# A change to a kernel

A Trainium2 kernel in raw Bass. Each change is traced through the code before it is run; then its result is given, and at the end why.

## The inputs

The reference program's inputs, by name, type and shape:

~~~text
L0_attn_x: float32 [8, 512, 128]
L0_attn_Wq: float32 [128, 128]
L0_attn_bq: float32 [128]
L0_attn_Wk: float32 [128, 128]
L0_attn_bk: float32 [128]
L0_attn_Wv: float32 [128, 128]
L0_attn_bv: float32 [128]
L0_attn_temperature: float32 [16, 1, 1]
L0_ffn_wqkv: float32 [2, 128, 1536]
L0_ffn_q_scale: float32 [2, 64]
L0_ffn_k_scale: float32 [2, 64]
L0_ffn_wo: float32 [2, 512, 128]
L0_ffn_ln_g: float32 [2, 128]
L0_ffn_ln_b: float32 [2, 128]
L0_ffn_w1: float32 [2, 128, 682]
L0_ffn_b1: float32 [2, 682]
L0_ffn_w2: float32 [2, 341, 128]
L0_ffn_b2: float32 [2, 128]
L0_c: float32 [8, 128]
L0_wmod: float32 [128, 768]
~~~

## The kernel

This version passes the check below. Parts that the changes do not touch are left out, as marked.

~~~python
from contextlib import ExitStack
import numpy as np
import concourse.bass as bass
from concourse import mybir
F32 = mybir.dt.float32
F32R = mybir.dt.float32r
BF16 = mybir.dt.bfloat16
ALU = mybir.AluOpType
ACT = mybir.ActivationFunctionType
AX = mybir.AxisListType
P = 128
B, T, D = 8, 512, 128
J = T // P
HA, DA = 16, 8
HQ = 4
L = 2
H, DH, W = 8, 64, 64
INNER = H * DH
PAIRS = H // 2
NW = T // W
HID = (D * 4 * 2) // 3
CH = [P, P, HID - 2 * P]
LN_EPS = 1e-5
NORM_MIN2 = 1e-24
SHIFT2 = 2.0 ** 20
MASKED = -3.0e38
EXP_LN = "natural_log_exp_and_others"
A_BANKS = 3
A_UNITS = [(hh, j, q) for hh in range(HQ) for j in range(J) for q in range(HQ)]
A_ORDER = [("xT", 0), ("xT", 1), "qT", "k", "v"] + A_UNITS
A_USE = {s: i for i, s in enumerate(A_ORDER)}
A_PER = len(A_ORDER) // A_BANKS
B_BANKS = 4
AT_UNITS = [(p, g) for p in range(PAIRS) for g in range(2)]
NU = len(AT_UNITS)
PT_LAG, AV_LAG = 2, 3
PR_SLOTS = 3
def b_order():
    out = [("x2T", 0), ("x2T", 1)]
    for l in range(L):
        for i in range(J):
            out += [("q", l, i), ("k", l, i)]
        for i in range(J):
            out += [("qT", l, i), ("kT", l, i)]
        out += [("v", l, i) for i in range(J)]
        for n in range(NU + AV_LAG):
            for name, lag in (("sim", 0), ("pT", PT_LAG), ("av", AV_LAG)):
                if 0 <= n - lag < NU:
                    out.append((name, l, n - lag))
        out += [("wo", l), ("tok", l), ("lnT", l)]
        for c in range(3):
            out += [("gate", l, c), ("up", l, c)]
        out.append(("w2", l))
    return out + [("yT", 0), ("yT", 1)]
UNITS_AFTER = {("enter",): 3}
for _l in range(L):
    UNITS_AFTER["norm", _l] = 4
    UNITS_AFTER.update({("heads", _l, i): 1 for i in range(J)})
    UNITS_AFTER.update({("v", _l, i): 1 for i in range(J)})
    UNITS_AFTER.update({("att", _l, n): 2 for n in range(7 + _l)})
    UNITS_AFTER["wo", _l] = 0 if _l else 2
    UNITS_AFTER["ln", _l] = 0 if _l else 3
    UNITS_AFTER["down", _l] = 0 if _l else 2
LEAD = 2
LAG = 3
def units_after(*place):
    names = list(UNITS_AFTER)
    if place not in UNITS_AFTER:
        return range(0)
    first = sum(UNITS_AFTER[n] for n in names[:names.index(place)])
    return range(first, first + UNITS_AFTER[place])
assert sum(UNITS_AFTER.values()) == len(A_UNITS)
B_ORDER = b_order()
B_USE = {s: i for i, s in enumerate(B_ORDER)}
assert len(A_ORDER) % A_BANKS == 0 and len(B_ORDER) % B_BANKS == 0
B_PER = len(B_ORDER) // B_BANKS
GROUPS = [(hh, j) for hh in range(HQ) for j in range(J)]
E_RING = 3
X_SLOTS = 3
N_W = 6
N_COLS = 2 + 3 * L + 6 * L + B
LN_CHAIN = 2 + 3
B_CHAIN = (LN_CHAIN + 3) * L
def build(nc, x, wmod, wqkv1, wqkv, wo, w1, w2, cols_in, rows_in_, rotary, out):
    with ExitStack() as ctx:
        def sb(name, shape, dt=F32):
            return ctx.enter_context(nc.sbuf_tensor(name, shape, dt))
        def sem(name):
            return ctx.enter_context(nc.semaphore(name))
        wqkv1_sb = sb("wqkv1_sb", [D, 3, D])
        wq_sb, wk_sb, wv_sb = (wqkv1_sb[:, n, :] for n in range(3))
        wqkv_sb = sb("wqkv_sb", [D, L, 3 * INNER])
        wo_sb = sb("wo_sb", [P, L, PAIRS, D])
        w1_sb = sb("w1_sb", [D, L, 2 * HID])
        w2_sb = sb("w2_sb", [P, L, 3, D])
        cols = sb("cols", [P, N_COLS])
        bq_col, temp_col = cols[:, 0:1], cols[:, 1:2]
        b2_col, lng_col, lnb_col = ([cols[:, 2 + n * L + l:3 + n * L + l] for l in range(L)] for n in range(3))
        b1_col = [[[cols[0:CH[k], n:n + 1] for k in range(3) for n in [2 + 3 * L + (l * 2 + a) * 3 + k]]
                   for a in range(2)] for l in range(L)]
        c_col = cols[:, N_COLS - B:N_COLS]
        rows = sb("rows", [P, 2 * D + 2 * L * DH])
        bk_bc, bv_bc = rows[:, 0:D], rows[:, D:2 * D]
        scale_bc = rows[:, 2 * D:].rearrange("p (w l d) -> p l w d", w=2, l=L)
        rot = sb("rot", [P, L, J, 2, 2, DH])
        gate_bc = sb("gate_bc", [P, 2, B, D])
        mod_col = sb("mod_col", [D, B, 4])
        cT = sb("cT", [D, 3, B])
        ident = sb("ident", [P, P])
        ident_h = sb("ident_h", [P, P], BF16)
        mask = sb("mask", [P, 8 * 2 * W], BF16)
        x_sb = sb("x_sb", [P, X_SLOTS, J, D])
        stats, mv = sb("stats", [P, J, 6]), sb("mv", [P, J, 2])
        stats1, mv1 = sb("stats1", [P, J, 6]), sb("mv1", [P, J, 2])
        var1, logs1, rstd1, tmp1 = (sb(n, [P, J]) for n in ("var1", "logs1", "rstd1", "tmp1"))
        var_e, logs, rstd0, tmp4 = (sb(n, [P, J]) for n in ("var_e", "logs", "rstd0", "tmp4"))
        qT = sb("qT", [D, J, P])
        hi, lo = sb("hi", [P, 2, J, D], F32R), sb("lo", [P, 2, J, D], F32R)
        k_rows = sb("k_rows", [P, HQ, HQ, T], F32R)
        v_rows = sb("v_rows", [P, HQ, T], F32R)
        neg_max = sb("neg_max", [P, len(A_UNITS)])
        z = sb("z", [P, len(A_UNITS)])
        rz = sb("rz", [P, len(A_UNITS)])
        E = sb("E", [P, E_RING, HQ, T])
        kf = E[:, 0, 0:2, :].rearrange("p n (j f) -> p n j f", j=J)
        hT = E[:, 0, 2, :].rearrange("p (j n) -> p j n", j=J)
        xn = E[:, 0, 3, :].rearrange("p (j f) -> p j f", j=J)
        qz = sb("qz", [P, HQ, J, HQ, 32])
        stats2, mv2 = sb("stats2", [P, J, 6]), sb("mv2", [P, J, 2])
        var2, logs2, rstd02, tmp2 = (sb(n, [P, J]) for n in ("var2", "logs2", "rstd02", "tmp2"))
        y = sb("y", [D, T])
        hs = sb("hs", [D, T])
        rot_work = sb("rot_work", [P, 4, INNER])
        xn2 = rot_work[:, 0].rearrange("p (j f) -> p j f", j=J)
        sq, sinp = rot_work[:, 0:2], rot_work[:, 2:4]
        pr = rot_work[:, 0:PR_SLOTS].rearrange("p s (w n) -> p s w n", w=4)
        work = sb("work", [P, 2 * J * INNER])
        qk = work[:, :].rearrange("p (i w n) -> p i w n", i=J, w=2)
        v_al = work[:, 0:J * INNER].rearrange("p (i n) -> p i n", i=J)
# ... lines 140 to 152 left out
        banks = [ctx.enter_context(nc.psum_tensor(f"bank{n}", [P, 512], F32)) for n in range(8)]
        O_BANK = banks[3]
        k_scr = nc.dram_tensor("k_scr", (HQ, HQ, 4, DA, T), F32)
        v_scr = nc.dram_tensor("v_scr", (HQ, HQ, 4, DA, T), F32)
# ... lines 157 to 196 left out
        def a_at(step):
            return A_USE[step] % A_BANKS, A_USE[step] // A_BANKS
        def b_at(step):
            return B_USE[step] % B_BANKS, B_USE[step] // B_BANKS
        credited = a_free + b_free + [rows_in, av_done, parts_out, o_read, stored, ss_ready, rot_sum]
        def passed(eng, s, n):
            eng.wait_ge(s, n + 1)
        def a_take(pe, b, step):
            k, n = a_at(step)
            passed(pe, a_free[k], b * A_PER + n)
            return banks[k], a_full[k]
        def a_see(eng, b, step):
            k, n = a_at(step)
            eng.wait_ge(a_full[k], b * A_PER + n + 1)
            return banks[k], a_free[k]
        def a_done(eng, b, step):
            k, n = a_at(step)
            passed(eng, a_free[k], b * A_PER + n + 1)
        def b_take(pe, b, step, *read):
            k, n = b_at(step)
            need = {k: n}
            for other in read:
                kk, m = b_at(other)
                need[kk] = max(need.get(kk, 0), m + 1)
            for kk, m in need.items():
                passed(pe, b_free[kk], b * B_PER + m)
            return banks[4 + k], b_full[k]
        def b_see(eng, b, step):
            k, n = b_at(step)
            eng.wait_ge(b_full[k], b * B_PER + n + 1)
            return banks[4 + k], b_free[k]
        def b_done(eng, b, *steps):
            need = {}
            for step in steps:
                k, n = b_at(step)
                need[k] = max(need.get(k, 0), n + 1)
            for k, n in need.items():
                passed(eng, b_free[k], b * B_PER + n)
        def stand(eng):
            eng.wait_ge(s_setup, 1)
        def y_done(eng, b, l, half):
            if half:
                b_done(eng, b, ("wo", l))
            elif l:
                b_done(eng, b, ("w2", l - 1))
            else:
                b_done(eng, b, ("x2T", 0), ("x2T", 1))
        block = ctx.enter_context(nc.Block())
        @block.sync
        def _(sp):
            def load(dst, src, s=s_w):
                sp.dma_start(dst, src).then_inc(s, 16)
# ... lines 249 to 260 left out
            def a_load(b):
                sp.dma_start(x_sb[:, b % X_SLOTS], x[b].rearrange("(p j) f -> p j f", j=J)).then_inc(x_loaded, 16)
            def a_parts(b):
                for n, (scr, parts) in enumerate(((k_scr, (hi, hi, lo, lo)), (v_scr, (hi, lo, hi, lo)))):
                    sp.wait_ge(parts_ready, b * 2 + n + 1)
                    for t, part in enumerate(parts):
                        sp.dma_start(scr[:, :, t].rearrange("q h d s -> (q h) d s"),
                                     part[:, n].rearrange("p j f -> p (j f)").bitcast(F32)).then_inc(parts_out, 16)
                passed(sp, parts_out, b * 16 * 8 + 16 * 8)
                for hh in range(HQ):
                    sp.dma_start(k_rows[32 * hh:32 * hh + 32, hh].bitcast(F32),
                                 k_scr[:, hh].rearrange("q t d s -> (t d) q s")).then_inc(rows_in, 16)
                sp.dma_start(v_rows[:].bitcast(F32), v_scr[:].rearrange("q h t d s -> (h t d) q s")).then_inc(rows_in, 16)
            def b_shift_v(b, l):
                b_done(sp, b, ("v", l, J - 1))
                sp.dma_start(v_sh[W:P, :, :], v_al[0:W, :, :]).then_inc(v_shifted, 16)
                sp.dma_start(v_sh[0:W, 1:J, :], v_al[W:P, 0:J - 1, :]).then_inc(v_shifted, 16)
            def b_store(b):
                sp.wait_ge(out_ready, b + 1)
                sp.dma_start(out[b].rearrange("(p j) f -> p j f", j=J), gated).then_inc(stored, 16)
            def batch(b, prep=None):
                if prep is not None:
                    stand(sp)
                    passed(sp, stored, 16 * b)
                    a_load(prep)
                for l in range(L):
                    b_shift_v(b, l)
                if prep is not None:
                    a_parts(prep)
                b_store(b)
            a_load(0)
# ... lines 292 to 301 left out
        def _(pool):
# ... lines 303 to 318 left out
            def b_rotary(b, l, n):
                i, w = divmod(n, 2)
                b_done(pool, b, ("qk"[w], l, i))
                pool.tensor_tensor(qk[:, i, w, :], qk[:, i, w, :], sinp[:, n % 2, :], ALU.add).then_inc(rot_sum, 1)
            def b_probs(b, l, u):
                pool.wait_ge(rz2_ready, (b * L + l) * NU + u + 1)
                pool.tensor_tensor(pr[:, u % PR_SLOTS], pr[:, u % PR_SLOTS],
                                   rz2[:, u, :].unsqueeze(2).broadcast_to([P, 4, 2 * W]),
                                   ALU.mult).then_inc(pr_ready, 1)
            with pool.Fori(0, B) as b:
                for l in range(L):
                    for n in range(2 * J):
                        b_rotary(b, l, n)
                    for u in range(NU):
                        b_probs(b, l, u)
        @block.scalar
        def _(act):
# ... lines 336 to 339 left out
            def a_rsqrt(b):
                act.wait_ge(a_var, b + 1)
                act.activation(logs[:], var_e[:], ACT.Ln).then_inc(a_log, 1)
                act.wait_ge(a_log, b + 1)
                act.activation(rstd0[:], logs[:], ACT.Exp, scale=-0.5).then_inc(a_rstd, 1)
            def a_modulate(b):
                for n in range(2):
                    stand(act)
                    bank, free = a_see(act, b, ("xT", n))
                    act.activation(hT[:, 2 * n:2 * n + 2], bank[:, 0:2 * P].rearrange("p (j n) -> p j n", j=2),
                                   ACT.Identity, scale=mod_col[:, b, 0:1], bias=mod_col[:, b, 1:2]).then_inc(free, 1)
            def a_queries(b):
                bank, free = a_see(act, b, "qT")
                act.activation(qT[:], bank[:].rearrange("p (j n) -> p j n", j=J), ACT.Identity,
                               bias=bq_col).then_inc(free, 1)
            def a_exp(b, n):
                g, q = divmod(n, HQ)
                bank, free = a_see(act, b, A_UNITS[n])
                act.wait_ge(max_ready, b * len(A_UNITS) + n + 1)
                if q == 0:
                    passed(act, av_done, b * len(GROUPS) + max(g - E_RING + 1, 0))
                act.activation(E[:, g % E_RING, q, :], bank[:], ACT.Exp, bias=neg_max[:, n:n + 1],
                               accum_out=z[:, n:n + 1]).then_inc(free, 1)
            def b_rsqrt(b, l):
                act.wait_ge(b_var, b * L + l + 1)
                act.activation(logs2[:], var2[:], ACT.Ln).then_inc(b_log, 1)
                act.wait_ge(b_log, b * L + l + 1)
                act.activation(rstd02[:], logs2[:], ACT.Exp, scale=-0.5).then_inc(b_rstd, 1)
            def b_enter_rsqrt(b):
                act.wait_ge(x2_var, b + 1)
                act.activation(logs1[:], var1[:], ACT.Ln).then_inc(x2_log, 1)
                act.wait_ge(x2_log, b + 1)
                act.activation(rstd1[:], logs1[:], ACT.Exp, scale=-0.5).then_inc(x2_rstd, 1)
            def b_enter(b):
                y_rows = y[:].rearrange("f (p j) -> f j p", j=J)
                for n in range(2):
                    stand(act)
                    bank, free = b_see(act, b, ("x2T", n))
                    act.activation(y_rows[:, 2 * n:2 * n + 2], bank[:, 0:2 * P].rearrange("p (j n) -> p j n", j=2),
                                   ACT.Identity, scale=mod_col[:, b, 2:3],
                                   bias=mod_col[:, b, 3:4]).then_inc(free, 1)
            def b_shift(b, l, half):
                y_done(act, b, l, half)
                act.activation(hs[0:W, :], y[0:W, :], ACT.Copy).then_inc(hs_low, 1)
            def b_square(b, l, n):
                i, w = divmod(n, 2)
                bank, _ = b_see(act, b, ("qk"[w], l, i))
                passed(act, ss_ready, (b * L + l) * 2 * J + max(n - 1, 0))
                act.activation(sq[:, n % 2], bank[:], ACT.Square).then_inc(sq_ready, 1)
            def b_norm(b, l):
                act.wait_ge(ss_all, b * L + l + 1)
                act.activation(nlog[:], ss[:], ACT.Ln).then_inc(ss_log, 1)
                act.wait_ge(ss_log, b * L + l + 1)
                act.activation(rn[:], nlog[:], ACT.Exp, scale=-0.5).then_inc(ss_rsqrt, 1)
            def b_heads(b, l, i):
                bank, _ = b_see(act, b, ("qT", l, i))
                act.activation(q_bd[0:W, :, 2 * i:2 * i + 2, 0, :],
                               bank[:].rearrange("p (c w t) -> p c w t", c=PAIRS, w=2)[0:W],
                               ACT.Copy).then_inc(q_low, 1)
                bank, free = b_see(act, b, ("kT", l, i))
                act.activation(kT[:, :, W + P * i:W + P * i + P], bank[:].rearrange("p (c t) -> p c t", c=PAIRS),
                               ACT.Copy).then_inc(free, 1)
            def b_values(b, l, i):
                bank, free = b_see(act, b, ("v", l, i))
                act.activation(v_al[:, i, :], bank[:], ACT.Copy).then_inc(free, 1)
            def b_exp(b, l, u):
                bank, free = b_see(act, b, ("sim", l, u))
                act.wait_ge(max2, (b * L + l) * NU + u + 1)
                if u >= PR_SLOTS:
                    b_see(act, b, ("pT", l, u - PR_SLOTS))
                for w in range(4):
                    last = act.activation(pr[:, u % PR_SLOTS, w, :], bank[:, 2 * W * w:2 * W * (w + 1)], ACT.Exp,
                                          bias=neg2[:, u, w:w + 1], accum_out=z2[:, u, w:w + 1])
                last.then_inc(free, 1)
            def b_probsT(b, l, u):
                bank, free = b_see(act, b, ("pT", l, u))
                if l == 0 and u == 0:
                    passed(act, stored, 16 * b)
                if u >= 2:
                    b_see(act, b, ("av", l, u - 2))
                act.activation(prT[:, u % 2], bank[:].rearrange("p (w n) -> p w n", w=4), ACT.Copy).then_inc(free, 1)
            def b_ln(b, l):
                bank, free = b_see(act, b, ("lnT", l))
                act.activation(h2T, bank[:], ACT.Identity, scale=lng_col[l], bias=lnb_col[l]).then_inc(free, 1)
            def b_gelu(b, l, k):
                bank, free = b_see(act, b, ("gate", l, k))
                if k == 2:
                    b_done(act, b, ("up", l, 0))
                act.activation(gel[k % 2][0:CH[k]], bank[0:CH[k]], ACT.Gelu,
                               bias=b1_col[l][1][k]).then_inc(free, 1)
            def a_units(b, *place):
                for n in units_after(*place) if b is not None else ():
                    a_exp(b, n)
            def batch(b, nxt=None, prep=None):
                act.preload_act_table_set(EXP_LN)
                b_enter(b)
                a_units(nxt, "enter")
                for l in range(L):
                    b_shift(b, l, 0)
                    for n in range(2 * J):
                        b_square(b, l, n)
                    a_units(nxt, "norm", l)
                    b_norm(b, l)
                    for i in range(J):
                        b_heads(b, l, i)
                        a_units(nxt, "heads", l, i)
                    for i in range(J):
                        b_values(b, l, i)
                        a_units(nxt, "v", l, i)
                    if l == L - 1 and prep is not None:
                        a_rsqrt(prep)
                    for u in range(NU + PT_LAG):
                        if u < NU:
                            b_exp(b, l, u)
                        if u >= PT_LAG:
                            b_probsT(b, l, u - PT_LAG)
                        a_units(nxt, "att", l, u)
                    a_units(nxt, "wo", l)
                    if l == L - 1 and prep is not None:
                        a_modulate(prep)
                    b_shift(b, l, 1)
                    if l == L - 1 and nxt is not None:
                        b_enter_rsqrt(nxt)
                    b_rsqrt(b, l)
                    if l == L - 1 and prep is not None:
                        a_queries(prep)
                    a_units(nxt, "ln", l)
                    b_ln(b, l)
                    for k in range(3):
                        b_gelu(b, l, k)
                    if l < L - 1:
                        act.preload_act_table_set(EXP_LN)
                    a_units(nxt, "down", l)
            act.preload_act_table_set(EXP_LN)
            a_rsqrt(0)
            a_modulate(0)
            a_queries(0)
            for n in range(len(A_UNITS)):
                a_exp(0, n)
            a_rsqrt(1)
            a_modulate(1)
            a_queries(1)
            b_enter_rsqrt(0)
            with act.Fori(0, B - 2) as b:
                batch(b, b + 1, b + 2)
            batch(B - 2, B - 1)
            batch(B - 1)
        @block.vector
        def _(dve):
            def chained(s, per):
                state = [0, 0]
                def start(b):
                    state[:] = [b * per, 0]
                def link(ins):
                    state[1] += 1
                    ins.then_inc(s, 1)
                    dve.wait_ge(s, state[0] + state[1])
                def end():
                    assert state[1] == per, state
                return start, link, end
            s_start, s_link, _ = chained(s_chain, 0)
            ln_start, ln_link, ln_end = chained(ln_chain, LN_CHAIN)
            split_start, split_link, split_end = chained(split_chain, 2)
            a_start, a_link, a_end = chained(a_chain, len(GROUPS))
            enter_start, enter_link, enter_end = chained(enter_chain, LN_CHAIN)
            b_start, b_link, b_end = chained(b_chain, B_CHAIN)
            for s in credited:
                dve.sem_inc(s, 1)
            s_start(0)
            s_link(dve.memset(qz[:], 0.0))
            s_link(dve.memset(q_bd[:], 0.0))
            s_link(dve.memset(kT[:, :, 0:W], 0.0))
            s_link(dve.memset(hs[W:P, 0:1], 0.0))
            dve.wait_ge(s_silexp, 1)
            s_link(dve.tensor_scalar(cT[:, 1, :], cT[:, 1, :], 1.0, None, ALU.add))
            s_link(dve.reciprocal(cT[:, 2, :], cT[:, 1, :]))
            dve.tensor_tensor(cT[:, 1, :], c_col, cT[:, 2, :], ALU.mult).then_inc(s_sil, 1)
            dve.wait_ge(s_mod, 1)
            m = banks[0][:, 0:4 * B].rearrange("p (m b) -> p m b", m=4)
            s_link(dve.tensor_scalar(mod_col[:, :, 0], m[:, 0], 1.0, None, ALU.add))
            s_link(dve.tensor_copy(mod_col[:, :, 1], m[:, 1]))
            s_link(dve.tensor_scalar(mod_col[:, :, 2], m[:, 2], 1.0, None, ALU.add))
            s_link(dve.tensor_copy(mod_col[:, :, 3], m[:, 3]))
            for n in range(4):
                s_link(dve.tensor_copy(gate_bc[:, :, 2 * n:2 * n + 2, :],
                                       banks[1 + n][:].rearrange("p (b g f) -> p g b f", b=2, g=2)))
            raw = gate_bc[:].rearrange("p g b f -> p (g b f)")
            sign, size = (E[:, n].rearrange("p q s -> p (q s)") for n in range(2))
            s_link(dve.tensor_scalar(sign, raw, 0.0, 2.0, ALU.is_ge, ALU.mult))
            s_link(dve.scalar_tensor_tensor(size, raw, -1.0, raw, ALU.mult, ALU.max))
            s_link(dve.tensor_scalar(size, size, 0.25, None, ALU.max))
            s_link(dve.scalar_tensor_tensor(raw, sign, -1.0, size, ALU.add, ALU.mult))
            dve.wait_ge(s_rot, 16 * L)
            dve.wait_ge(s_w, 16 * N_W)
            for l in range(L):
                for w in range(2):
# ... lines 536 to 543 left out
            dve.wait_ge(s_mask_both, 16)
            dve.tensor_scalar(bk_bc, bk_bc, temp_col, None, ALU.mult).then_inc(s_setup, 1)
            dve.wait_ge(s_setup, 1)
            def var_of(src, stats, mv, var, link, ready):
                for j in range(J):
                    last = dve.bn_stats(stats[:, j, :], src[:, j, :])
                link(last)
                dve.tensor_copy(var, ident[:, 0:J])
                for j in range(J):
                    last = dve.bn_aggr(mv[:, j, :], stats[:, j, :])
                link(last)
                dve.tensor_scalar(var, mv[:, :, 1], LN_EPS, None, ALU.add).then_inc(ready, 1)
            def newton(v, r, t, link):
                link(dve.scalar_tensor_tensor(t, v, -0.5, r, ALU.mult, ALU.mult))
                link(dve.tensor_tensor(t, t, r, ALU.mult))
                link(dve.scalar_tensor_tensor(r, t, 1.5, r, ALU.add, ALU.mult))
            def normalize(dst, src, mv, rstd):
                for j in range(J):
                    last = dve.tensor_scalar(dst[:, j, :], src[:, j, :], mv[:, j, 0:1], rstd[:, j:j + 1],
                                             ALU.subtract, ALU.mult)
                return last
            def a_var_of(b):
                ln_start(b)
                stand(dve)
                dve.wait_ge(x_loaded, 16 * b + 16)
                var_of(x_sb[:, b % X_SLOTS], stats, mv, var_e[:], ln_link, a_var)
            def a_normalize(b):
                dve.wait_ge(a_rstd, b + 1)
                newton(var_e[:], rstd0[:], tmp4[:], ln_link)
                normalize(xn, x_sb[:, b % X_SLOTS], mv, rstd0).then_inc(xn_ready, 1)
                ln_end()
            def a_split(b):
                split_start(b)
                for n, step in enumerate("kv"):
                    bank, free = a_see(dve, b, step)
                    src = bank[:].rearrange("p (j f) -> p j f", j=J)
                    if n == 0:
                        passed(dve, parts_out, b * 16 * 8)
                        dve.scalar_tensor_tensor(kf[:, n], src, temp_col,
                                                 bk_bc.unsqueeze(1).broadcast_to([P, J, D]),
                                                 ALU.mult, ALU.add).then_inc(free, 1)
                    else:
                        dve.tensor_tensor(kf[:, n], src, bv_bc.unsqueeze(1).broadcast_to([P, J, D]),
                                          ALU.add).then_inc(free, 1)
                    a_done(dve, b, step)
                    split_link(dve.tensor_copy(hi[:, n], kf[:, n]))
                    dve.tensor_tensor(lo[:, n], kf[:, n], hi[:, n].bitcast(F32), ALU.subtract).then_inc(parts_ready, 1)
                split_end()
            def a_max(b, n):
                bank, _ = a_see(dve, b, A_UNITS[n])
                dve.tensor_reduce(neg_max[:, n:n + 1], bank[:], AX.X, ALU.max, negate=True).then_inc(max_ready, 1)
            def a_weigh(b, g):
                hh, j = GROUPS[g]
                a_done(dve, b, A_UNITS[HQ * g + HQ - 1])
                a_link(dve.reciprocal(rz[:, HQ * g:HQ * g + HQ], z[:, HQ * g:HQ * g + HQ]))
                if g == 0:
                    a_done(dve, b, "qT")
                dve.tensor_tensor(qz[:, hh, j, :, DA * hh:DA * hh + DA],
                                  qT[:, j, :].rearrange("p (q h d) -> p q h d", q=HQ, h=HQ)[:, :, hh, :],
                                  rz[:, HQ * g:HQ * g + HQ].unsqueeze(2).broadcast_to([P, HQ, DA]),
                                  ALU.mult).then_inc(qz_ready, 1)
            def a_residual(b):
                passed(dve, av_done, b * len(GROUPS) + len(GROUPS))
                dve.tensor_tensor(xn, O_BANK[:].rearrange("p (j f) -> p j f", j=J),
                                  gate_bc[:, 0, b, :].unsqueeze(1).broadcast_to([P, J, D]),
                                  ALU.mult).then_inc(o_read, 1)
                passed(dve, o_read, b + 1)
                xb = x_sb[:, b % X_SLOTS]
                dve.tensor_tensor(xb, xb, xn, ALU.add).then_inc(x2_ready, 1)
                a_end()
            def b_enter_var(b):
                enter_start(b)
                stand(dve)
                dve.wait_ge(x2_ready, b + 1)
                var_of(x_sb[:, b % X_SLOTS], stats1, mv1, var1[:], enter_link, x2_var)
            def b_enter_normalize(b):
                dve.wait_ge(x2_rstd, b + 1)
                newton(var1[:], rstd1[:], tmp1[:], enter_link)
                normalize(xn2, x_sb[:, b % X_SLOTS], mv1, rstd1).then_inc(xn2_ready, 1)
                enter_end()
            def b_shift(b, l, half):
                y_done(dve, b, l, half)
                dve.tensor_copy(hs[W:P, 1:T], y[W:P, 0:T - 1]).then_inc(hs_up, 1)
# ... lines 627 to 641 left out
            def b_norm(b, l):
                passed(dve, ss_ready, (b * L + l + 1) * 2 * J)
                dve.tensor_scalar(ss[:], ss[:], NORM_MIN2, SHIFT2, ALU.max, ALU.mult).then_inc(ss_all, 1)
                dve.wait_ge(ss_rsqrt, b * L + l + 1)
                newton(ss[:], rn[:], nt[:], b_link)
                for i in range(J):
                    passed(dve, rot_sum, (b * L + l) * 2 * J + 2 * i + 2)
                    v = qk[:, i].rearrange("p w (h d) -> p (w h) d", h=H)
                    dve.tensor_tensor(v, v, rn[:, i].rearrange("p w h -> p (w h)").unsqueeze(2)
                                      .broadcast_to([P, 2 * H, DH]), ALU.mult).then_inc(qk_ready, 1)
            def b_heads(b, l, i):
                bank, free = b_see(dve, b, ("qT", l, i))
                dve.wait_ge(q_low, (b * L + l) * J + i + 1)
                dve.tensor_copy(q_bd[W:P, :, 2 * i:2 * i + 2, 1, :],
                                bank[:].rearrange("p (c w t) -> p c w t", c=PAIRS, w=2)[W:P]).then_inc(free, 1)
            def b_pad_v(b, l):
                b_see(dve, b, ("v", l, 0))
                dve.memset(v_sh[0:W, 0, :], 0.0).then_inc(v_pad, 1)
            def b_max(b, l, u):
                bank, _ = b_see(dve, b, ("sim", l, u))
                dve.tensor_reduce(neg2[:, u, :], bank[:].rearrange("p (w n) -> p w n", w=4), AX.X, ALU.max,
                                  negate=True).then_inc(max2, 1)
            def b_sums(b, l, u):
                b_done(dve, b, ("sim", l, u))
                dve.reciprocal(rz2[:, u, :], z2[:, u, :]).then_inc(rz2_ready, 1)
            def b_heads_out(b, l, u):
                p, g = AT_UNITS[u]
                bank, free = b_see(dve, b, ("av", l, u))
                src = bank[:].rearrange("p (w h t) -> p w h t", w=4, h=2)
                dst = oT[:, p, 4 * W * g:4 * W * (g + 1)].rearrange("p (w t) -> p w t", w=4)
                dve.tensor_copy(dst[0:W], src[0:W, :, 0, :])
                dve.tensor_copy(dst[W:P], src[W:P, :, 1, :]).then_inc(free, 1)
            def b_residual(b, l):
                bank, free = b_see(dve, b, ("wo", l))
                y_read(dve, b, l, 0)
                dve.tensor_tensor(y[:], bank[:], y[:], ALU.add).then_inc(free, 1)
            def y_read(dve, b, l, half):
                dve.wait_ge(hs_low, (b * L + l) * 2 + half + 1)
                dve.wait_ge(hs_up, (b * L + l) * 2 + half + 1)
            def b_ln_var(b, l):
                stand(dve)
                bank, _ = b_see(dve, b, ("tok", l))
                var_of(bank[:].rearrange("p (j f) -> p j f", j=J), stats2, mv2, var2[:], b_link, b_var)
            def b_ln(b, l):
                bank, free = b_see(dve, b, ("tok", l))
                src = bank[:].rearrange("p (j f) -> p j f", j=J)
                dve.wait_ge(b_rstd, b * L + l + 1)
                newton(var2[:], rstd02[:], tmp2[:], b_link)
                normalize(hn, src, mv2, rstd02).then_inc(free, 1)
            def b_up(b, l, k):
                bank, free = b_see(dve, b, ("up", l, k))
                b_done(dve, b, ("gate", l, k))
                dve.scalar_tensor_tensor(up[k][0:CH[k]], bank[0:CH[k]], b1_col[l][0][k],
                                         gel[k % 2][0:CH[k]], ALU.add, ALU.mult).then_inc(free, 1)
            def b_down(b, l):
                bank, free = b_see(dve, b, ("w2", l))
                y_read(dve, b, l, 1)
                dve.scalar_tensor_tensor(y[:], bank[:], b2_col[l], y[:], ALU.add, ALU.add).then_inc(free, 1)
            def b_out(b):
                for n in range(2):
                    bank, free = b_see(dve, b, ("yT", n))
                    dve.tensor_tensor(gated[:, 2 * n:2 * n + 2], bank[:, 0:2 * P].rearrange("p (j f) -> p j f", j=2),
                                      gate_bc[:, 1, b, :].unsqueeze(1).broadcast_to([P, 2, D]),
                                      ALU.mult).then_inc(free, 1)
                b_done(dve, b, ("yT", 0), ("yT", 1))
                dve.tensor_tensor(gated, gated, x_sb[:, b % X_SLOTS], ALU.add).then_inc(out_ready, 1)
                b_end()
            def a_unit(b, n):
                if n == 0:
                    a_start(b)
                if n < len(A_UNITS):
                    a_max(b, n)
                if n >= HQ - 1 + LAG - 1 and (n - (HQ - 1 + LAG - 1)) % HQ == 0:
                    a_weigh(b, (n - (HQ - 1 + LAG - 1)) // HQ)
            def a_units(b, *place):
                for n in units_after(*place) if b is not None else ():
                    a_unit(b, n)
            def a_finish(b):
                for n in range(len(A_UNITS), len(A_UNITS) + LAG):
                    a_unit(b, n)
                a_residual(b)
            def batch(b, nxt=None, prep=None):
                a_units(nxt, "enter")
                b_start(b)
                for l in range(L):
                    b_shift(b, l, 0)
                    for n in range(2 * J):
                        b_rotate(b, l, n)
                    a_units(nxt, "norm", l)
                    b_norm(b, l)
                    for i in range(J):
                        b_heads(b, l, i)
                        a_units(nxt, "heads", l, i)
                    b_pad_v(b, l)
                    for i in range(J):
                        a_units(nxt, "v", l, i)
                    if l == L - 1 and prep is not None:
                        a_var_of(prep)
                    for u in range(NU + AV_LAG):
                        if u < NU:
                            b_max(b, l, u)
                        if 1 <= u <= NU:
                            b_sums(b, l, u - 1)
                        if u >= AV_LAG:
                            b_heads_out(b, l, u - AV_LAG)
                        a_units(nxt, "att", l, u)
                        if l == L - 1 and u == NU and nxt is not None:
                            a_finish(nxt)
                            b_enter_var(nxt)
                            if prep is not None:
                                a_normalize(prep)
                    a_units(nxt, "wo", l)
                    b_residual(b, l)
                    b_shift(b, l, 1)
                    if l == L - 1 and nxt is not None:
                        b_enter_normalize(nxt)
                    b_ln_var(b, l)
                    a_units(nxt, "ln", l)
                    b_ln(b, l)
                    if l == L - 1 and prep is not None:
                        a_split(prep)
                    for k in range(3):
                        b_up(b, l, k)
                    a_units(nxt, "down", l)
                    b_down(b, l)
                b_out(b)
            a_var_of(0)
            a_normalize(0)
            a_split(0)
            for n in range(len(A_UNITS)):
                a_unit(0, n)
            a_var_of(1)
            a_finish(0)
            a_normalize(1)
            b_enter_var(0)
            a_split(1)
            b_enter_normalize(0)
            with dve.Fori(0, B - 2) as b:
                batch(b, b + 1, b + 2)
            batch(B - 2, B - 1)
            batch(B - 1)
        @block.tensor
        def _(pe):
            pe.wait_ge(s_c, 32)
            pe.wait_ge(s_sil, 1)
            sil = cT[:, 1, :]
            for n, m in enumerate((1, 0, 4, 3)):
                pe.matmul(banks[0][:, B * n:B * (n + 1)], wmod_sb[:, D * m:D * (m + 1)], sil, start=True, stop=True)
            for b in range(B):
                for n, m in enumerate((2, 5)):
                    o = (b % 2) * 2 * D + n * D
                    last = pe.matmul(banks[1 + b // 2][:, o:o + D], sil[:, b:b + 1].broadcast_to([D, P]),
                                     wmod_sb[:, D * m:D * (m + 1)], start=True, stop=True)
            last.then_inc(s_mod, 1)
            pe.wait_ge(s_setup, 1)
            pe.wait_ge(s_w, 16 * N_W)
            pe.wait_ge(s_ident, 2)
            def a_transpose(b):
                pe.wait_ge(xn_ready, b + 1)
                for n in range(2):
                    bank, full = a_take(pe, b, ("xT", n))
                    for j in range(2):
                        last = pe.transpose(bank[:, P * j:P * (j + 1)], xn[:, 2 * n + j, :], ident[:])
                    last.then_inc(full, 1)
            def a_project(b):
                for n in range(2):
                    a_done(pe, b, ("xT", n))
                bank, full = a_take(pe, b, "qT")
                pe.matmul(bank[:], wq_sb, E[:, 0, 2, :], start=True, stop=True).then_inc(full, 1)
                for step, w in (("k", wk_sb), ("v", wv_sb)):
                    bank, full = a_take(pe, b, step)
                    for j in range(J):
                        last = pe.matmul(bank[:, D * j:D * (j + 1)], hT[:, j, :], w, start=True, stop=True)
                    last.then_inc(full, 1)
            def a_scores(b, n):
                hh, j, q = A_UNITS[n]
                if n == 0:
                    passed(pe, rows_in, (b + 1) * 16 * (HQ + 1))
                bank, full = a_take(pe, b, A_UNITS[n])
                pe.matmul(bank[:], k_rows[:, hh, q, P * j:P * (j + 1)], v_rows[:, q, :],
                          start=True, stop=True).then_inc(full, 1)
            def a_values(b, g):
                hh, j = GROUPS[g]
                pe.wait_ge(qz_ready, b * len(GROUPS) + g + 1)
                if g == 0:
                    passed(pe, o_read, b)
                for q in range(HQ):
                    last = pe.matmul(O_BANK[32 * q:32 * q + 32, :], qz[:, hh, j, q, :], E[:, g % E_RING, q, :],
                                     start=(g == 0), stop=(g == len(GROUPS) - 1))
                last.then_inc(av_done, 1)
            def b_enter(b):
                pe.wait_ge(xn2_ready, b + 1)
                for n in range(2):
                    bank, full = b_take(pe, b, ("x2T", n))
                    for j in range(2):
                        last = pe.transpose(bank[:, P * j:P * (j + 1)], xn2[:, 2 * n + j, :], ident[:])
                    last.then_inc(full, 1)
            def hs_wait(b, l, half):
                pe.wait_ge(hs_low, (b * L + l) * 2 + half + 1)
                pe.wait_ge(hs_up, (b * L + l) * 2 + half + 1)
            def b_project(b, l, i, w):
                bank, full = b_take(pe, b, ("qkv"[w], l, i))
                pe.matmul(bank[:], hs[:, P * i:P * (i + 1)], wqkv_sb[:, l, INNER * w:INNER * (w + 1)],
                          start=True, stop=True).then_inc(full, 1)
            def b_heads(b, l, i):
                pe.wait_ge(qk_ready, (b * L + l) * J + i + 1)
                for w in range(2):
                    bank, full = b_take(pe, b, (("qT", "kT")[w], l, i))
                    for p in range(PAIRS):
                        last = pe.transpose(bank[:, P * p:P * (p + 1)], qk[:, i, w, P * p:P * (p + 1)], ident[:])
                    last.then_inc(full, 1)
            def b_scores(b, l, u):
                p, g = AT_UNITS[u]
                tiles = [(s, l, 2 * g + i) for s in ("qT", "kT") for i in range(2)] if u < 2 else []
                bank, full = b_take(pe, b, ("sim", l, u), *tiles)
                pe.matmul(bank[:], ident_h[:], mask[:, (1 if g else 0) * 512:(2 if g else 1) * 512],
                          start=True, stop=False)
                for w in range(4):
                    n = 4 * g + w
                    last = pe.matmul(bank[:, 2 * W * w:2 * W * (w + 1)], q_bd[:, p, n].rearrange("p h t -> p (h t)"),
                                     kT[:, p, W * n:W * n + 2 * W], start=False, stop=(w == 3))
                last.then_inc(full, 1)
            def b_probsT(b, l, u):
                pe.wait_ge(pr_ready, (b * L + l) * NU + u + 1)
                bank, full = b_take(pe, b, ("pT", l, u))
                for w in range(4):
                    last = pe.transpose(bank[:, P * w:P * (w + 1)], pr[:, u % PR_SLOTS, w, :], ident[:])
                last.then_inc(full, 1)
            def b_values(b, l, u):
                p, g = AT_UNITS[u]
                if u == 0:
                    pe.wait_ge(v_shifted, (b * L + l + 1) * 32)
                    pe.wait_ge(v_pad, b * L + l + 1)
                tiles = [("v", l, i) for i in range(J)] if u == 0 else []
                bank, full = b_take(pe, b, ("av", l, u), ("pT", l, u), *tiles)
                for w in range(4):
                    n = 4 * g + w
                    v = v_al[:, n // 2] if n % 2 else v_sh[:, n // 2]
                    last = pe.matmul(bank[:, P * w:P * (w + 1)], v[:, P * p:P * (p + 1)], prT[:, u % 2, w, :],
                                     start=True, stop=True)
                last.then_inc(full, 1)
            def b_project_out(b, l):
                bank, full = b_take(pe, b, ("wo", l), *(("av", l, u) for u in range(NU)))
                for p in range(PAIRS):
                    last = pe.matmul(bank[:], wo_sb[:, l, p, :], oT[:, p, :], start=(p == 0), stop=(p == PAIRS - 1))
                last.then_inc(full, 1)
            def b_ln_in(b, l):
                hs_wait(b, l, 1)
                bank, full = b_take(pe, b, ("tok", l))
                for i in range(J):
                    last = pe.transpose(bank[:, P * i:P * (i + 1)], hs[:, P * i:P * (i + 1)], ident[:])
                last.then_inc(full, 1)
            def b_ln_out(b, l):
                bank, full = b_take(pe, b, ("lnT", l), ("tok", l))
                for i in range(J):
                    last = pe.transpose(bank[:, P * i:P * (i + 1)], hn[:, i, :], ident[:])
                last.then_inc(full, 1)
            def b_hidden(b, l, k, a):
                bank, full = b_take(pe, b, (("up", "gate")[a], l, k), ("lnT", l))
                o = a * HID + P * k
                pe.matmul(bank[0:CH[k]], w1_sb[:, l, o:o + CH[k]], h2T, start=True, stop=True).then_inc(full, 1)
            def b_down(b, l):
                bank, full = b_take(pe, b, ("w2", l), *(("up", l, k) for k in range(3)))
                for k in range(3):
                    last = pe.matmul(bank[:], w2_sb[0:CH[k], l, k, :], up[k][0:CH[k]], start=(k == 0), stop=(k == 2))
                last.then_inc(full, 1)
            def b_leave(b):
                y_rows = y[:].rearrange("f (p j) -> f j p", j=J)
                for n in range(2):
                    bank, full = b_take(pe, b, ("yT", n), ("w2", L - 1))
                    for j in range(2):
                        last = pe.transpose(bank[:, P * j:P * (j + 1)], y_rows[:, 2 * n + j, :], ident[:])
                    last.then_inc(full, 1)
            def a_unit(b, n):
                if n + LEAD < len(A_UNITS):
                    a_scores(b, n + LEAD)
                if n >= HQ - 1 + LAG and (n - (HQ - 1 + LAG)) % HQ == 0:
                    a_values(b, (n - (HQ - 1 + LAG)) // HQ)
            def a_units(b, *place):
                for n in units_after(*place) if b is not None else ():
                    if n == 0:
                        a_begin(b)
                    a_unit(b, n)
            def a_begin(b):
                for n in range(LEAD):
                    a_scores(b, n)
            def a_finish(b):
                for n in range(len(A_UNITS), len(A_UNITS) + LAG):
                    a_unit(b, n)
            def batch(b, nxt=None, prep=None):
                b_enter(b)
                a_units(nxt, "enter")
                for l in range(L):
                    hs_wait(b, l, 0)
                    for i in range(J):
                        for w in range(2):
                            b_project(b, l, i, w)
                    a_units(nxt, "norm", l)
                    for i in range(J):
                        b_heads(b, l, i)
                        a_units(nxt, "heads", l, i)
                    for i in range(J):
                        b_project(b, l, i, 2)
                        a_units(nxt, "v", l, i)
                    for u in range(NU + AV_LAG):
                        if u < NU:
                            b_scores(b, l, u)
                        if PT_LAG <= u < NU + PT_LAG:
                            b_probsT(b, l, u - PT_LAG)
                        if u >= AV_LAG:
                            b_values(b, l, u - AV_LAG)
                        a_units(nxt, "att", l, u)
                        if l == L - 1 and u == NU and nxt is not None:
                            a_finish(nxt)
                    b_project_out(b, l)
                    a_units(nxt, "wo", l)
                    if l == L - 1 and prep is not None:
                        a_transpose(prep)
                    b_ln_in(b, l)
                    if l == L - 1 and prep is not None:
                        a_project(prep)
                    a_units(nxt, "ln", l)
                    b_ln_out(b, l)
                    for k in range(3):
                        b_hidden(b, l, k, 1)
                        b_hidden(b, l, k, 0)
                    a_units(nxt, "down", l)
                    b_down(b, l)
                b_leave(b)
            a_transpose(0)
            a_project(0)
            a_begin(0)
            for n in range(len(A_UNITS)):
                a_unit(0, n)
            a_finish(0)
            a_transpose(1)
            a_project(1)
            with pe.Fori(0, B - 2) as b:
                batch(b, b + 1, b + 2)
            batch(B - 2, B - 1)
            batch(B - 1)
def laid_out(inputs):
    a = {n[3:]: np.asarray(v) for n, v in inputs.items()}
    cols = np.zeros((P, N_COLS), np.float32)
    cols[:, 0] = a["attn_bq"]
    cols[:, 1] = np.repeat(a["attn_temperature"].reshape(-1), DA)
    for l in range(L):
        cols[:, 2 + l] = a["ffn_b2"][l]
        cols[:, 2 + L + l] = a["ffn_ln_g"][l]
        cols[:, 2 + 2 * L + l] = a["ffn_ln_b"][l]
        for h in range(2):
            for k in range(3):
                cols[:CH[k], 2 + 3 * L + (l * 2 + h) * 3 + k] = a["ffn_b1"][l, h * HID + P * k:][:CH[k]]
    cols[:, N_COLS - B:] = a["c"].T
    w2 = np.zeros((L, 3 * P, D), np.float32)
    w2[:, :HID] = a["ffn_w2"]
    return {
        "x": a["attn_x"], "wmod": a["wmod"],
        "wqkv1": np.stack([a["attn_Wq"], a["attn_Wk"], a["attn_Wv"]], 1),
        "wqkv": a["ffn_wqkv"].transpose(1, 0, 2),
        "wo": a["ffn_wo"].reshape(L, PAIRS, P, D).transpose(2, 0, 1, 3),
        "w1": a["ffn_w1"].transpose(1, 0, 2),
        "w2": w2.reshape(L, 3, P, D).transpose(2, 0, 1, 3),
        "cols": cols,
        "rows": np.concatenate([a["attn_bk"], a["attn_bv"], a["ffn_q_scale"].reshape(-1), a["ffn_k_scale"].reshape(-1)]),
        "rotary": rotary_tables(),
    }
def rotary_tables():
    half = np.arange(0, DH, 2, dtype=np.float32)
    inv = (np.float32(1.0) / np.float32(10000.0) ** (half / np.float32(DH))).astype(np.float32)
    t = np.arange(T, dtype=np.float32)
    freqs = t[:, None] * inv[None, :]
    freqs = np.concatenate([freqs, freqs], -1).astype(np.float64)
    base = (half + np.float32(0.4 * DH)) / np.float32(1.4 * DH)
    power = (t - T // 2) / np.float32(W // 2)
    scale = base[None, :].astype(np.float32) ** power[:, None]
    scale = np.concatenate([scale, scale], -1).astype(np.float64)
    sign = np.where(np.arange(DH) < DH // 2, -1.0, 1.0)
    cos, sin = np.cos(freqs), np.sin(freqs) * sign
    q = np.stack([cos * scale, sin * scale], 1) * 8.0 * 1024.0
    k = np.stack([cos / scale, sin / scale], 1) * 1024.0
    tab = np.stack([q, k], 1).astype(np.float32)
    return np.ascontiguousarray(tab.reshape(J, P, 2, 2, DH).transpose(1, 0, 2, 3, 4))
def kernel(**inputs):
    import concourse.bacc as _bacc
    from concourse.bass_utils import run_bass_kernel_spmd as _run
    nc = _bacc.Bacc("TRN2", target_bir_lowering=False, num_devices=1)
    arrays, args = {}, []
    for name, a in laid_out(inputs).items():
        a = np.ascontiguousarray(a)
        arrays[f"in_{name}"] = a
        args.append(nc.dram_tensor(f"in_{name}", a.shape, mybir.dt.from_np(a.dtype), kind="ExternalInput").ap())
    out = nc.dram_tensor("out", (B, T, D), F32, kind="ExternalOutput").ap()
# ... lines 1035 to 1038 left out
~~~

## The check

Each version is built for the chip and then run in the instruction-level simulator with its race detector on. The run must end, and the outputs must be finite and agree with the reference within bounds. A version can fail by a data race, a semaphore race, a deadlock, NaN or inf, wrong values, a read of memory that it has not written, or a refusal by the build. The simulator fills memory that was never written with NaN and refuses most reads of bytes that still belong to an earlier tile. The race detector takes semaphore waits and drains, with what follows from them, as order. Queue order serves between TensorE's matmuls and transposes, except in the row-tile case below; on another engine it does not order a compute instruction's write after an earlier compute instruction's read, whatever the distance. It also counts as data races, when nothing orders them, two engines on one PSUM bank and 32-partition quadrant, reads included; two matmuls from different row tiles of one tiling mode into one bank and quadrant; and two Pool instructions in which different Q7 cores both read or both write the same 16 partitions, the cores being counted from each operand's start partition. A wait on an engine's compute instruction covers its earlier compute instructions. Most reads of SBUF or PSUM bytes last written under another tensor's name are refused, padding included.

## Change 1, to the kernel above

~~~diff
--- before.py
+++ after.py
@@ -57,11 +57,11 @@
     UNITS_AFTER["norm", _l] = 4
     UNITS_AFTER.update({("heads", _l, i): 1 for i in range(J)})
     UNITS_AFTER.update({("v", _l, i): 1 for i in range(J)})
-    UNITS_AFTER.update({("att", _l, n): 2 for n in range(7 + _l)})
+    UNITS_AFTER.update({(s, _l, n): 1 for n in range(7 + _l) for s in ("scores", "values")})
     UNITS_AFTER["wo", _l] = 0 if _l else 2
     UNITS_AFTER["ln", _l] = 0 if _l else 3
     UNITS_AFTER["down", _l] = 0 if _l else 2
-LEAD = 2
+LEAD = 1
 LAG = 3
 def units_after(*place):
     names = list(UNITS_AFTER)
@@ -451,13 +451,14 @@
                     for u in range(NU + PT_LAG):
                         if u < NU:
                             b_exp(b, l, u)
+                        a_units(nxt, "scores", l, u)
                         if u >= PT_LAG:
                             b_probsT(b, l, u - PT_LAG)
-                        a_units(nxt, "att", l, u)
+                        a_units(nxt, "values", l, u)
                     a_units(nxt, "wo", l)
+                    b_shift(b, l, 1)
                     if l == L - 1 and prep is not None:
                         a_modulate(prep)
-                    b_shift(b, l, 1)
                     if l == L - 1 and nxt is not None:
                         b_enter_rsqrt(nxt)
                     b_rsqrt(b, l)
@@ -740,22 +741,24 @@
                     for u in range(NU + AV_LAG):
                         if u < NU:
                             b_max(b, l, u)
+                        a_units(nxt, "scores", l, u)
                         if 1 <= u <= NU:
                             b_sums(b, l, u - 1)
                         if u >= AV_LAG:
                             b_heads_out(b, l, u - AV_LAG)
-                        a_units(nxt, "att", l, u)
-                        if l == L - 1 and u == NU and nxt is not None:
-                            a_finish(nxt)
-                            b_enter_var(nxt)
-                            if prep is not None:
-                                a_normalize(prep)
+                        a_units(nxt, "values", l, u)
+                    if l == L - 1 and nxt is not None:
+                        a_finish(nxt)
+                        if prep is not None:
+                            a_normalize(prep)
                     a_units(nxt, "wo", l)
                     b_residual(b, l)
                     b_shift(b, l, 1)
                     if l == L - 1 and nxt is not None:
+                        b_enter_var(nxt)
+                    b_ln_var(b, l)
+                    if l == L - 1 and nxt is not None:
                         b_enter_normalize(nxt)
-                    b_ln_var(b, l)
                     a_units(nxt, "ln", l)
                     b_ln(b, l)
                     if l == L - 1 and prep is not None:
@@ -946,11 +949,12 @@
                     for u in range(NU + AV_LAG):
                         if u < NU:
                             b_scores(b, l, u)
+                        a_units(nxt, "scores", l, u)
                         if PT_LAG <= u < NU + PT_LAG:
                             b_probsT(b, l, u - PT_LAG)
                         if u >= AV_LAG:
                             b_values(b, l, u - AV_LAG)
-                        a_units(nxt, "att", l, u)
+                        a_units(nxt, "values", l, u)
                         if l == L - 1 and u == NU and nxt is not None:
                             a_finish(nxt)
                     b_project_out(b, l)
~~~

### Trace

1. The diff, hunk by hunk.
 - Schedule table: ("att", l, n) with 2 units becomes ("scores", l, n) and ("values", l, n) with 1 each. LEAD goes from 2 to 1, which touches how far PE runs ahead in banks 0 to 2.
 - Scalar: one a_units call becomes two, around b_probsT; b_shift(b, l, 1) moves ahead of a_modulate(prep).
 - Vector: the same split around b_sums and b_heads_out. a_finish(nxt) and a_normalize(prep) leave the u loop for the place after it. b_enter_var(nxt) goes after b_shift, and b_ln_var goes before b_enter_normalize. These touch xn, x_sb, stats1, stats2, qz_ready, x2_ready and x2_var.
 - Tensor: the same split around b_probsT and b_values. The `u == NU` test with a_finish(nxt) stays inside the u loop.

2. Does the table still sum to 64, in call order? Enter gives 3. Layer 0 gives 4+4+4+14+2+3+2 = 33, layer 1 gives 4+4+4+16 = 28, total 64. The comprehension has n outside and s inside, so keys run scores 0, values 0, scores 1, and so on, as the three engines call them. Layer 0 attention holds units 15 to 28. Layer 1 attention holds 48 to 63, with 62 at scores 7 and 63 at values 7. Scalar's loop has u up to 9, so it reaches u = 7. The assert holds.

3. Does LEAD = 1 starve or overrun the A banks? a_begin issues scores(0), and a_unit(n) issues scores(n+1) while n+1 < 64, so unit 62 issues 63 and all are covered. Unit s sits at A_USE 5+s. scores(n+1) reuses the bank of unit n-2 and waits in a_take for `passed(pe, a_free[k], ...)`, which a_exp(n-2) increments. Sample n = 50 (scores place u = 1, layer 1): it needs exp(48) at scores place u = 0 on Scalar, already behind. At n = 0, scores(1) is use 6 and needs use 3 ("k") freed by a_split. Both are reachable.

4. Does Scalar's exp find its inputs? a_exp(n) needs scores(n), issued by PE at unit n-1, and max(n), issued by Vector at the same place. At q == 0 it needs av_done for group g-3, which PE issues at unit 4g-6. All are earlier or equal places. For E reuse, the av_done wait names the matmuls that read the old slot.

5. Does the new split form a cycle inside an ordinary u? On PE at u, b_probsT(u-2) waits for pr_ready, fed by Pool after rz2_ready from b_sums(u-2), which Vector runs at its u-1. a_values(g) comes at PE unit 6+4g and a_weigh(g) at Vector unit 5+4g. For g = 12: PE unit 54 is scores place u = 3, and Vector unit 53 is values place u = 2, behind b_heads_out for unit -1, which does not exist at u = 2. For g = 14: PE unit 62 is scores u = 7, and Vector unit 61 is values u = 6, behind heads_out(3), whose matmuls PE issued at u = 6. For odd alignment none arises, as 6+4g is always even and so a scores place here. Each wait points backwards.

6. What about group 15? a_values(15) has n - 6 = 60, so n = 66, and a_weigh(15) has n - 5 = 60, so n = 65. Both lie beyond 63, so for nxt both run only inside a_finish, whose range is 64 to 66. The last weigh inside the table is g = 14 at n = 61.

7. Where does each engine now reach a_finish(nxt)? PE in layer 1 at u = 8: b_probsT(6), b_values(5), no units, then a_finish. Unit 66 executes `pe.wait_ge(qz_ready, b * len(GROUPS) + g + 1)` with b = nxt = 1 and g = 15, so it needs 32. Vector's earlier increments give 16 from batch 0 in the prologue and 15 from groups 0 to 14, making 31.

8. Can Vector supply increment 32? It must leave `for u in range(NU + AV_LAG)`, which is u = 0 to 10. At u = 8 it runs b_sums(7) and b_heads_out(5), which PE's b_values(5) has fed. At u = 9 it runs b_heads_out(6), whose b_see waits for b_full of ("av", 1, 6). The only increment for that use is in PE's b_values(b, 1, 6), issued at PE's u = 9, behind the a_finish in its own stream. The engine's waits are met in stream order, so PE never reaches it.

9. Might a later b_full increment on the same bank satisfy Vector anyway? Every B-bank increment comes from PE through b_take, and PE stands at unit 66. Uses issued before that point cannot stand in, since the threshold is b * B_PER + n + 1 and counts exactly one increment per use. Might Scalar, Pool or SP increment qz_ready? The printed uses show only a_weigh doing it, and none of those engines takes part in qz. The cycle is PE on qz_ready 32, Vector on av 6, PE. It is closed in the first Fori trip, b = 0, on every schedule. Before the change Vector called a_finish at its own u = 8, ahead of heads_out(6), which is what opened the way for PE.

10. Could something fail sooner? The prologue keeps its order on Vector and Scalar. On PE only LEAD differs there, and in the prologue PE unit 66 sits against Vector's a_finish(0) with only a_var_of(1) between, which depends on a load and the setup alone. No B stage stands between them, so it finishes. In batch 0, layer 0 and layer 1 up to u = 8, the moved calls are only unit places; a_max and a_exp still hold a_see and max_ready. max_ready orders Vector's bank read before Scalar's.

11. Remaining moves, briefly. Scalar's b_shift before a_modulate writes hs[0:W] after y_done, which waits for Vector's residual through b_free of "wo"; that needs only the wo matmuls, so the new order is admissible. PE's b_ln_in waits for hs_low and hs_up, and both shifts are present. b_enter_var writes stats1 and var1, b_ln_var stats2 and var2, so no bytes are shared; x2_var precedes the wait on x2_rstd, and Scalar calls b_enter_rsqrt before b_rsqrt, matching Vector's new order of var steps. The b_chain and enter_chain links are separate counters. No fault appears in them, and none would be reached. b_rotate's body is left out, but it is not altered and holds no part of the cycle.

12. Weighing: the one fault found is certain and comes in the first looped batch. Vector's a_finish was moved behind the u loop while PE's stayed at u = 8, and group 15's weights are needed by PE before it issues the av work that Vector must evacuate first. The forecast is that the run stops with PE waiting on qz_ready and Vector on the full semaphore of av 6.

Verdict before the run: it deadlocks (chance of passing: 2 in 100).

### Result

The version deadlocked.

~~~text
DeadlockException: Deadlock detected!
simulate(): machine quiescent with 27 timeline(s) still parked — deadlock:
  core 0 I-142: parked on SemWait { wait: SyncWait { sync_type: semaphore, id: 127, ant_name: Some("parts_ready"), wait_mode: sem_ge_reg, wait_value: None, wait_reg: Some("SP_tmp_139") }, receive_overhead_ns: 0 }
  core 0 I-1433: parked on SemWait { wait: SyncWait { sync_type: semaphore, id: 136, ant_name: Some("b_full1"), wait_mode: sem_ge_reg, wait_value: None, wait_reg: Some("Activation_tmp_1430") }, receive_overhead_ns: 4 }
  core 0 I-223: parked on SemWait { wait: SyncWait { sync_type: semaphore, id: 141, ant_name: Some("b_free2"), wait_mode: sem_ge_reg, wait_value: None, wait_reg: Some("Pool_tmp_220") }, receive_overhead_ns: 35 }
  core 0 I-3476: parked on SemWait { wait: SyncWait { sync_type: semaphore, id: 137, ant_name: Some("b_full2"), wait_mode: sem_ge_reg, wait_value: None, wait_reg: Some("DVE_tmp_3468") }, receive_overhead_ns: 7 }
  core 0 I-5849: parked on SemWait { wait: SyncWait { sync_type: semaphore, id: 131, ant_name: Some("qz_ready"), wait_mode: sem_ge_reg, wait_value: None, wait_reg: Some("PE_tmp_5846") }, receive_overhead_ns: 29 }
[cut]
~~~

## Trying a fix

Steps 7 and 8 found this: `PE_tmp_5846` on `qz_ready` is PE's early `a_finish(nxt)`, and `DVE_tmp_3468` on `b_full2` is Vector in the loop. The repair puts PE's call behind its last `b_values`, which keeps Vector's intended move.

~~~diff
--- before.py
+++ after.py
@@ -956,6 +956,6 @@
                             b_values(b, l, u - AV_LAG)
                         a_units(nxt, "values", l, u)
-                        if l == L - 1 and u == NU and nxt is not None:
-                            a_finish(nxt)
+                    if l == L - 1 and nxt is not None:
+                        a_finish(nxt)
                     b_project_out(b, l)
                     a_units(nxt, "wo", l)
~~~

PE now issues av 6 and 7 before it waits for group 15, so Vector can leave its loop and supply the weights. `a_residual` then gets its last `av_done`, and `xn_ready` follows for `a_transpose(prep)`. Unit and bank counts stay the same. The new risk is a hazard hidden behind the stop: `a_normalize` rewrites `xn` without the `x2_ready` wait between, but the waits in `newton` cover the earlier read. That risk looks small. Chance of passing: 88 in 100.

The patched version passed the check.

The run confirms that PE and Vector now pass `a_finish(nxt)` in every batch that has a next one and that no race shows; the patched version was not run on a chip. The patch cures the fault and adds no wait. All of Vector's moves stay; what it gives up is group 15's place in PE's stream, ahead of `b_probsT(7)`, `b_values(6)` and `b_values(7)`.

## Why change 1 failed

The rule comes from the code: each engine meets its waits in program order, so no engine may wait for an increment that another can give only after a later instruction of the waiting engine. Before the change both engines called `a_finish(nxt)` at u == NU, Vector ahead of `b_heads_out(b, l, 6)`. A chip would hang too; the Trainium skill's page on debugging hangs lists unsatisfiable semaphore waits as a cause.

The trace in hindsight. The forecast was right, by the real cause; steps 7 to 9 decided it. Step 5 is false in "6+4g is always even and so a scores place" if taken for all attention: in layer 0 scores places hold 15 + 2u, so PE's units 18, 22 and 26 are values places; only layer 1 fits. Step 11 is false in "needs only the wo matmuls": `b_residual` also waits for hs_low and hs_up, and on Vector stands behind `a_finish` and `a_normalize(prep)`. Neither alters the finding. The patched version keeps LEAD = 1, the split places and the moves of step 11, so the check accepts them. The left-out b_rotate carried no weight.

To carry over. When a call is moved past other waits on one engine, here across the end of a loop, find the calls on the other engines that wait for its increments. Check that none of these increments now stands behind a wait which, directly or through other engines, only later instructions of a waiting engine can meet.
